# DLRM forward pass: embedding lookups, pairwise dot products, three-layer top network

A Trainium2 kernel in raw Bass, and a series of changes to it. Each change is traced through the code, then its result is given.

The batch is walked in units of 256 samples, each made of two halves of 128; five engine programs run the same unit sequence and are ordered only by counting semaphores. The sync engine loads ids and dense rows, Pool gathers the 19 cold tables by indirect DMA, and the tensor engine looks up the 7 hot tables as one-hot matmuls against a high and a low part of each table. The scalar engine copies transposed rows and lookup sums into `feats`; the tensor engine then multiplies four samples at a time, and the vector and scalar engines copy the diagonal blocks into `gram`. The sync engine stores `gram` to `scratch` and reloads its upper triangle into `z`, with `scratch` and `z` double-buffered by unit parity. `layers` for a unit runs one unit later on the tensor engine, and the scalar engine applies bias and Relu and stores `y`.

## The inputs

The reference program's inputs, by name, type and shape:

~~~text
r_dense_features: float32 [2048, 128]
ids: int32 [2048, 26]
tbl_0: float32 [1000, 128]
tbl_1: float32 [12500, 128]
tbl_2: float32 [12500, 128]
tbl_3: float32 [12500, 128]
tbl_4: float32 [12500, 128]
tbl_5: float32 [1000, 128]
tbl_6: float32 [1250, 128]
tbl_7: float32 [125000, 128]
tbl_8: float32 [1250, 128]
tbl_9: float32 [1000, 128]
tbl_10: float32 [1000, 128]
tbl_11: float32 [1000, 128]
tbl_12: float32 [12500, 128]
tbl_13: float32 [1000, 128]
tbl_14: float32 [1250, 128]
tbl_15: float32 [1250, 128]
tbl_16: float32 [1250, 128]
tbl_17: float32 [1000, 128]
tbl_18: float32 [1000, 128]
tbl_19: float32 [1000, 128]
tbl_20: float32 [12500, 128]
tbl_21: float32 [1250, 128]
tbl_22: float32 [1000, 128]
tbl_23: float32 [12500, 128]
tbl_24: float32 [1250, 128]
tbl_25: float32 [1000, 128]
W_top1: float32 [607, 512]
b_top1: float32 [512]
W_top2: float32 [512, 256]
b_top2: float32 [256]
W_top3: float32 [256, 1]
~~~

## The kernel

This version passes the check below.

~~~python
from contextlib import ExitStack
import concourse.bass as bass
from concourse import mybir
F32 = mybir.dt.float32
F32R = mybir.dt.float32r
I32 = mybir.dt.int32
U32 = mybir.dt.uint32
ALU = mybir.AluOpType
ACT = mybir.ActivationFunctionType
P = 128
SUB = 128
UNIT = 2 * SUB
HOT = (0, 5, 9, 10, 11, 13, 17)
NTAB = 26
NF = NTAB + 1
COLD = tuple(t for t in range(NTAB) if t not in HOT)
ORDER = (0,) + tuple(1 + t for t in COLD) + tuple(1 + t for t in HOT)
NCOLD, NHOT = len(COLD), len(HOT)
NPAIR = NF * (NF - 1) // 2
ZCH = 3
ZP = NPAIR // ZCH
PB = 4
BATCHES = [list(range(k, min(k + PB, NCOLD + 1))) for k in range(0, NCOLD + 1, PB)]
NB = len(BATCHES)
SLOT = 32
QUADS = SUB // 4
GQ = 8
GB = QUADS // GQ
LOW = NF // 2
def pair_rows():
    at, k = {}, P
    for a in range(NF):
        for b in range(a + 1, NF):
            at[a, b] = k
            k += 1
    return [at[min(ORDER[n], ORDER[m]), max(ORDER[n], ORDER[m])] for n in range(NF) for m in range(n + 1, NF)]
def pair_runs():
    runs, at = [], 0
    for n in range(NF - 1):
        m, left = n, NF - 1 - n
        while left:
            k = min(left, ZP - at % ZP)
            runs.append((n, m, at // ZP, at % ZP, k))
            at, m, left = at + k, m + k, left - k
    return runs
RUNS = pair_runs()
def reached(eng, semaphore, value):
    if not isinstance(value, int) or value > 0:
        eng.wait_ge(semaphore, value)
def settle(eng, passed):
    eng.sem_inc(passed, 1)
def dlrm(nc, dense, ids, ids_by_table, tables, W1, b1, W2, b2, W3, out):
    B, D = dense.shape
    H1, H2 = W2.shape
    O1, O2 = H1 // P, H2 // P
    NU = B // UNIT
    GROUPS = O1 + O2 + 1
    CH = {t: -(-tables[t].shape[0] // P) for t in HOT}
    assert len(set(CH.values())) == 1
    NCH = CH[HOT[0]]
    TP = tables[HOT[0]].shape[0] // NCH
    assert TP * NCH == tables[HOT[0]].shape[0] and D == P
    HC = NCH // 2
    PIECES = 2 * NHOT
    scratch = nc.dram_tensor("gram_scratch", [2, NF - 1, NF - 1, UNIT], F32, kind="Internal").ap()
    with ExitStack() as ctx:
        def sb(name, shape, dt=F32):
            return ctx.enter_context(nc.sbuf_tensor(name, shape, dt))
        def ps(name, shape, dt=F32):
            return ctx.enter_context(nc.psum_tensor(name, shape, dt))
        def sem(name):
            return ctx.enter_context(nc.semaphore(name))
        ident = sb("ident", [P, P])
        row_number = sb("row_number", [P, NCH])
        w1 = sb("w1", [P, 1 + ZCH, H1])
        w1_tail = sb("w1_tail", [P, H1])
        w2 = sb("w2", [P, O1, H2])
        w3 = sb("w3", [P, O2])
        bias1 = sb("bias1", [P, O1])
        bias2 = sb("bias2", [P, O2])
        hot_hi = sb("hot_hi", [P, NHOT, NCH, D], F32R)
        hot_lo = sb("hot_lo", [P, NHOT, NCH, D], F32R)
        ids_sb = sb("ids_sb", [P, 2, 2, NTAB], I32)
        rows = sb("rows", [P, 2, 1 + NCOLD, D])
        hot_ids = sb("hot_ids", [P, NHOT, UNIT], I32)
        onehot = sb("onehot", [P, 2, HC, UNIT], F32R)
        feats = sb("feats", [P, 4, SUB, SLOT])
        gram = sb("gram", [P, NF - 1, SUB])
        z = sb("z", [P, 2, ZCH, UNIT])
        h1 = sb("h1", [P, O1, UNIT])
        h2 = sb("h2", [P, O2, UNIT])
        y = sb("y", [1, UNIT])
        turned = ps("turned", [P, 2, PB, P])
        sums = ps("sums", [P, 2, 2 * UNIT])
        quads = ps("quads", [P, 2, GQ, P])
        ident_zero, ident_ready, rownum_ready = sem("ident_zero"), sem("ident_ready"), sem("rownum_ready")
        pad_ready = sem("pad_ready")
        w_loaded = sem("w_loaded")
        w1_merged = sem("w1_merged")
        staged = [sem(f"staged{t}") for t in range(NHOT)]
        hi_ready, hot_ready = sem("hi_ready"), sem("hot_ready")
        sp_passed, pool_passed = sem("sp_passed"), sem("pool_passed")
        ids_loaded = [sem("ids_loaded0"), sem("ids_loaded1")]
        dense_loaded = [sem(f"dense_loaded{a}") for a in range(2)]
        rows_loaded = [[sem(f"rows_loaded{a}_{k}") for k in range(NB)] for a in range(2)]
        hot_ids_loaded = sem("hot_ids_loaded")
        turned_ready, turned_taken = sem("turned_ready"), sem("turned_taken")
        onehot_ready, onehot_used = sem("onehot_ready"), sem("onehot_used")
        sum_ready, sum_taken = sem("sum_ready"), sem("sum_taken")
        quads_ready, quads_taken_v, quads_taken_s = sem("quads_ready"), sem("quads_taken_v"), sem("quads_taken_s")
        gram_stored = sem("gram_stored")
        z_loaded = [sem("z_loaded0"), sem("z_loaded1")]
        out_stored = sem("out_stored")
        def stage(t):
            per_buffer = SUB * SLOT // (NCH * D)
            at = t % per_buffer * NCH * D
            return feats[0:TP, 2 + t // per_buffer, :, :].rearrange("p s f -> p (s f)")[:, at:at + NCH * D]
        def sums_before(u):
            return 2 * NHOT + (NHOT + GROUPS) * (u - 1)
        def features(q, first, count):
            return feats[:, q, :, first:first + count].rearrange("p s f -> p f s")
        block = ctx.enter_context(nc.Block())
        @block.sync
        def _(sp):
            def load_ids(u, par):
                reached(sp, onehot_ready, PIECES * u)
                settle(sp, sp_passed)
                sp.dma_start(hot_ids[0:TP, :, :],
                             ids_by_table[0:NHOT, bass.ds(u * UNIT, UNIT)].unsqueeze(0).to_broadcast([TP, NHOT, UNIT])
                             ).then_inc(hot_ids_loaded, 16)
                for k in range(NB):
                    for a in range(2):
                        reached(sp, rows_loaded[a][k], 16 * sum(f > 0 for f in BATCHES[k]) * (u - 1))
                    settle(sp, sp_passed)
                sp.dma_start(ids_sb[:, par, :, :],
                             ids[bass.ds(u * UNIT, UNIT), :].rearrange("(a p) f -> p a f", p=P)
                             ).then_inc(ids_loaded[par], 16)
            def load_dense(u, a):
                reached(sp, turned_ready, 2 * NB * u - 2 * NB + a * NB + 1)
                settle(sp, sp_passed)
                sp.dma_start(rows[:, a, 0, :], dense[bass.ds(u * UNIT + a * SUB, SUB), :]
                             ).then_inc(dense_loaded[a], 16)
            def step(u, par, j, more):
                if more:
                    load_ids(u + 1, 1 - par)
                reached(sp, z_loaded[par], 16 * len(RUNS) * j)
                settle(sp, sp_passed)
                for a in range(2):
                    if more:
                        load_dense(u + 1, a)
                    reached(sp, quads_taken_v, 2 * GB * u + (a + 1) * GB)
                    reached(sp, quads_taken_s, 2 * GB * u + (a + 1) * GB)
                    settle(sp, sp_passed)
                    for n0, n1 in ((0, LOW), (LOW, NF - 1)):
                        sp.dma_start(scratch[par, n0:n1, n0:, a * SUB:(a + 1) * SUB], gram[n0:n1, n0:, :]
                                     ).then_inc(gram_stored, 16)
                reached(sp, gram_stored, 64 * u + 64)
                settle(sp, sp_passed)
                if not isinstance(u, int) or u > 0:
                    sp.wait_ge(sum_ready, sums_before(u))
                for n, m, c, p, k in RUNS:
                    sp.dma_start(z[p:p + k, par, c, :], scratch[par, n, m:m + k, :]).then_inc(z_loaded[par], 16)
            load_ids(0, 0)
            load_dense(0, 0)
            load_dense(0, 1)
            for t in range(NHOT):
                sp.dma_start(stage(t), tables[HOT[t]].rearrange("(p c) d -> p (c d)", c=NCH)).then_inc(staged[t], 16)
            sp.dma_start(w1[:, 0, :], W1[0:P, :]).then_inc(w_loaded, 16)
            sp.dma_start(w1_tail[:, :], W1[P + NPAIR:2 * P + NPAIR, :]).then_inc(w_loaded, 16)
            sp.dma_start(w1[0:ZP, 1:1 + ZCH, :], W1[P:P + NPAIR, :].rearrange("(c p) n -> p c n", p=ZP)
                         ).then_inc(w_loaded, 16)
            sp.dma_start(w2[:, :, :], W2.rearrange("(c p) n -> p c n", p=P)).then_inc(w_loaded, 16)
            sp.dma_start(w3[:, :], W3).then_inc(w_loaded, 16)
            sp.dma_start(bias1[:, :], b1).then_inc(w_loaded, 16)
            sp.dma_start(bias2[:, :], b2).then_inc(w_loaded, 16)
            step(0, 0, 0, True)
            with sp.Fori(0, (NU - 2) // 2) as i:
                step(2 * i + 1, 1, i, True)
                step(2 * i + 2, 0, i + 1, True)
            step(NU - 1, 1, NU // 2 - 1, False)
        @block.gpsimd
        def _(pool):
            nc.gpsimd.memset(ident[:, :], 0.0).then_inc(ident_zero, 1)
            pool.wait_ge(ident_zero, 1)
            nc.gpsimd.affine_select(out=ident[:, :], in_=ident[:, :], compare_op=ALU.not_equal, fill=1.0, base=0,
                                    pattern=[[-1, P]], channel_multiplier=1).then_inc(ident_ready, 1)
            nc.gpsimd.iota(row_number[:, :], pattern=[[1, NCH]], base=0, channel_multiplier=NCH,
                           allow_small_or_imprecise_dtypes=True).then_inc(rownum_ready, 1)
            def step(u, par, j):
                reached(pool, ids_loaded[par], 16 * j + 16)
                settle(pool, pool_passed)
                for a in range(2):
                    for k, batch in enumerate(BATCHES):
                        reached(pool, turned_ready, 2 * NB * u - 2 * NB + a * NB + k + 1)
                        settle(pool, pool_passed)
                        for f in batch:
                            if f == 0:
                                continue
                            t = COLD[f - 1]
                            nc.gpsimd.indirect_dma_start(
                                out=rows[:, a, f, :], out_offset=None, in_=tables[t],
                                in_offset=bass.IndirectOffsetOnAxis(ap=ids_sb[:, par, a, t:t + 1].bitcast(U32), axis=0),
                            ).then_inc(rows_loaded[a][k], 16)
            step(0, 0, 0)
            with pool.Fori(0, (NU - 2) // 2) as i:
                step(2 * i + 1, 1, i)
                step(2 * i + 2, 0, i + 1)
            step(NU - 1, 1, NU // 2 - 1)
        @block.tensor
        def _(pe):
            def transposes(u, par, a):
                for k, batch in enumerate(BATCHES):
                    if k == 0:
                        pe.wait_ge(dense_loaded[a], 16 * u + 16)
                    pe.wait_ge(rows_loaded[a][k], 16 * sum(f > 0 for f in batch) * (u + 1))
                    reached(pe, turned_taken, 2 * NB * u + a * NB + k - 1)
                    for n, f in enumerate(batch):
                        last = nc.tensor.transpose(turned[:, (a * NB + k) % 2, n, :], rows[:, a, f, :], ident[:, :])
                    last.then_inc(turned_ready, 1)
            def lookups(u, n, bank):
                for t in range(NHOT):
                    reached(pe, sum_taken, n + t - 1)
                    for c2 in range(2):
                        pe.wait_ge(onehot_ready, PIECES * u + 2 * t + c2 + 1)
                        for c in range(HC):
                            chunk = c2 * HC + c
                            nc.tensor.matmul(sums[:, (bank + t) % 2, 0:UNIT], hot_hi[0:TP, t, chunk, :],
                                             onehot[0:TP, c2, c, :], start=(chunk == 0), stop=False)
                            last = nc.tensor.matmul(sums[:, (bank + t) % 2, 0:UNIT], hot_lo[0:TP, t, chunk, :],
                                                    onehot[0:TP, c2, c, :], start=False, stop=(chunk == NCH - 1))
                        last.then_inc(sum_ready if c2 else onehot_used, 1)
            def products(u, par, a):
                q = 2 * par + a
                pe.wait_ge(sum_taken, NHOT if isinstance(u, int) and u == 0 else sums_before(u))
                pe.wait_ge(turned_taken, 2 * NB * u + (a + 1) * NB)
                for b in range(GB):
                    reached(pe, quads_taken_v, 2 * GB * u + a * GB + b - 1)
                    reached(pe, quads_taken_s, 2 * GB * u + a * GB + b - 1)
                    for g in range(GQ):
                        four = feats[:, q, 4 * (b * GQ + g):4 * (b * GQ + g + 1), :]
                        last = nc.tensor.matmul(quads[:, b % 2, g, 0:4 * (NF - 1)], four.rearrange("p s f -> p (s f)"),
                                                four[:, :, 1:NF], start=True, stop=True)
                    last.then_inc(quads_ready, 1)
            def layers(u, par, j, n, bank):
                def group(g, terms):
                    pe.wait_ge(sum_taken, n + g - 1)
                    for k, (lhs, rhs) in enumerate(terms):
                        last = nc.tensor.matmul(sums[0:lhs.shape[1], (bank + g) % 2, 0:UNIT], lhs, rhs,
                                                start=(k == 0), stop=(k == len(terms) - 1))
                    last.then_inc(sum_ready, 1)
                dense_t = feats[:, 2 * par:2 * par + 2, :, 0]
                pe.wait_ge(z_loaded[par], 16 * len(RUNS) * (j + 1))
                for o in range(O1):
                    cols = slice(o * P, (o + 1) * P)
                    group(o, [(w1[:, 0, cols], dense_t)]
                          + [(w1[0:ZP, 1 + c, cols], z[0:ZP, par, c, :]) for c in range(ZCH)])
                pe.wait_ge(sum_taken, n + O1)
                for o in range(O2):
                    group(O1 + o, [(w2[:, c, o * P:(o + 1) * P], h1[:, c, :]) for c in range(O1)])
                pe.wait_ge(sum_taken, n + O1 + O2)
                group(O1 + O2, [(w3[:, c:c + 1], h2[:, c, :]) for c in range(O2)])
            pe.wait_ge(rownum_ready, 1)
            pe.wait_ge(ident_ready, 1)
            pe.wait_ge(hot_ready, NHOT)
            lookups(0, 0, 0)
            transposes(0, 0, 0)
            lookups(1, NHOT, NHOT)
            pe.wait_ge(pad_ready, 2)
            products(0, 0, 0)
            transposes(0, 0, 1)
            products(0, 0, 1)
            pe.wait_ge(w_loaded, 16 * 7)
            pe.wait_ge(w1_merged, 1)
            def step(u, par, j, more):
                n, bank = sums_before(u), sums_before(par) % 2
                transposes(u, par, 0)
                if more:
                    lookups(u + 1, n, bank)
                    n, bank = n + NHOT, bank + NHOT
                products(u, par, 0)
                transposes(u, par, 1)
                layers(u - 1, 1 - par, j - 1 + par, n, bank)
                products(u, par, 1)
            with pe.Fori(0, (NU - 2) // 2) as i:
                step(2 * i + 1, 1, i, True)
                step(2 * i + 2, 0, i + 1, True)
            step(NU - 1, 1, NU // 2 - 1, False)
            n = sums_before(NU - 1) + GROUPS
            layers(NU - 1, 1, NU // 2 - 1, n, n)
        def take_quads(eng, copy, taken, samples, u, a):
            for b in range(GB):
                eng.wait_ge(quads_ready, 2 * GB * u + a * GB + b + 1)
                if b == 0:
                    reached(eng, gram_stored, 64 * u + 32 * a)
                for s in samples:
                    block_s = quads[32 * s:32 * s + NF - 1, b % 2, :, s * (NF - 1):(s + 1) * (NF - 1)]
                    at = 4 * b * GQ + s
                    last = copy(gram[0:NF - 1, :, at:at + 4 * GQ - s:4], block_s.rearrange("p g m -> p m g"))
                last.then_inc(taken, 1)
        @block.vector
        def _(dve):
            nc.vector.memset(feats[:, 0:2, :, NF:SLOT], 0.0).then_inc(pad_ready, 1)
            for t in range(NHOT):
                dve.wait_ge(hi_ready, t + 1)
                nc.vector.tensor_tensor(hot_lo[0:TP, t, :, :].rearrange("p c d -> p (c d)"), stage(t),
                                        hot_hi[0:TP, t, :, :].rearrange("p c d -> p (c d)").bitcast(F32),
                                        ALU.subtract).then_inc(hot_ready, 1)
            dve.wait_ge(hot_ready, NHOT)
            nc.vector.memset(feats[:, 2:4, :, NF:SLOT], 0.0).then_inc(pad_ready, 1)
            def make_onehots(u, n):
                dve.wait_ge(hot_ids_loaded, 16 * u + 16)
                for t in range(NHOT):
                    for c2 in range(2):
                        if c2 == 0:
                            reached(dve, onehot_used, NHOT * u + t)
                        else:
                            reached(dve, sum_ready, n + t)
                        for c in range(HC):
                            chunk = c2 * HC + c
                            last = nc.vector.tensor_scalar(onehot[0:TP, c2, c, :], hot_ids[0:TP, t, :],
                                                           row_number[0:TP, chunk:chunk + 1], None, ALU.is_equal)
                        last.then_inc(onehot_ready, 1)
            def step(u, more):
                if more:
                    make_onehots(u + 1, NHOT if isinstance(u, int) and u == 0 else sums_before(u))
                for a in range(2):
                    take_quads(dve, nc.vector.tensor_copy, quads_taken_v, (0, 1), u, a)
            dve.wait_ge(rownum_ready, 1)
            make_onehots(0, 0)
            step(0, True)
            dve.wait_ge(w_loaded, 16 * 7)
            nc.vector.tensor_tensor(w1[:, 0, :], w1[:, 0, :], w1_tail[:, :], ALU.add).then_inc(w1_merged, 1)
            with dve.Fori(0, (NU - 2) // 2) as i:
                step(2 * i + 1, True)
                step(2 * i + 2, True)
            step(NU - 1, False)
        @block.scalar
        def _(act):
            def take_turned(u, par, a):
                for k, batch in enumerate(BATCHES):
                    act.wait_ge(turned_ready, 2 * NB * u + a * NB + k + 1)
                    nc.scalar.activation(features(2 * par + a, batch[0], len(batch)),
                                         turned[:, (a * NB + k) % 2, 0:len(batch), :], ACT.Copy
                                         ).then_inc(turned_taken, 1)
            def take_lookups(u, par, n, bank):
                for t in range(NHOT):
                    act.wait_ge(sum_ready, n + t + 1)
                    nc.scalar.activation(feats[:, 2 * par:2 * par + 2, :, 1 + NCOLD + t],
                                         sums[:, (bank + t) % 2, 0:UNIT].rearrange("p (a s) -> p a s", a=2), ACT.Copy
                                         ).then_inc(sum_taken, 1)
            def take_layers(u, n, bank):
                def group(g, out_ap, m, func, **more):
                    act.wait_ge(sum_ready, n + g + 1)
                    nc.scalar.activation(out_ap, sums[0:m, (bank + g) % 2, 0:UNIT], func, **more
                                         ).then_inc(sum_taken, 1)
                for o in range(O1):
                    group(o, h1[:, o, :], P, ACT.Relu, bias=bias1[:, o:o + 1])
                for o in range(O2):
                    group(O1 + o, h2[:, o, :], P, ACT.Relu, bias=bias2[:, o:o + 1])
                reached(act, out_stored, 16 * u)
                group(O1 + O2, y[0:1, :], 1, ACT.Copy)
                act.wait_ge(sum_taken, n + GROUPS)
                act.dma_start(out[bass.ds(u * UNIT, UNIT), :].rearrange("n o -> o n"), y[0:1, :]
                              ).then_inc(out_stored, 16)
            def take_products(u, a):
                take_quads(act, lambda o, i: nc.scalar.activation(o, i, ACT.Copy), quads_taken_s, (2, 3), u, a)
            for t in range(NHOT):
                act.wait_ge(staged[t], 16)
                nc.scalar.activation(hot_hi[0:TP, t, :, :].rearrange("p c d -> p (c d)"), stage(t), ACT.Copy
                                     ).then_inc(hi_ready, 1)
            take_lookups(0, 0, 0, 0)
            take_turned(0, 0, 0)
            act.wait_ge(hot_ready, NHOT)
            take_lookups(1, 1, NHOT, NHOT)
            take_products(0, 0)
            take_turned(0, 0, 1)
            take_products(0, 1)
            act.wait_ge(w_loaded, 16 * 7)
            def step(u, par, more):
                n, bank = sums_before(u), sums_before(par) % 2
                take_turned(u, par, 0)
                if more:
                    take_lookups(u + 1, 1 - par, n, bank)
                    n, bank = n + NHOT, bank + NHOT
                take_products(u, 0)
                take_turned(u, par, 1)
                take_layers(u - 1, n, bank)
                take_products(u, 1)
            with act.Fori(0, (NU - 2) // 2) as i:
                step(2 * i + 1, 1, True)
                step(2 * i + 2, 0, True)
            step(NU - 1, 1, False)
            n = sums_before(NU - 1) + GROUPS
            take_layers(NU - 1, n, n)
            act.wait_ge(out_stored, 16 * NU)
def kernel(**inputs):
    import numpy as np
    import concourse.bacc as bacc
    from concourse.bass_utils import run_bass_kernel_spmd as run
    nc = bacc.Bacc("TRN2", target_bir_lowering=False, num_devices=1)
    arrays = {}
    def given(name, a):
        a = np.ascontiguousarray(a)
        arrays[name] = a
        return nc.dram_tensor(name, a.shape, mybir.dt.from_np(a.dtype), kind="ExternalInput").ap()
    B = inputs["r_dense_features"].shape[0]
    dense = given("dense", inputs["r_dense_features"])
    ids = given("ids", inputs["ids"])
    ids_by_table = given("ids_by_table", np.asarray(inputs["ids"]).T[list(HOT)])
    tables = [given(f"table{t}", inputs[f"tbl_{t}"]) for t in range(NTAB)]
    W1 = np.asarray(inputs["W_top1"])
    order = list(range(P)) + pair_rows() + list(range(P + NPAIR, 2 * P + NPAIR))
    W1 = given("W1", W1[order])
    W2 = given("W2", inputs["W_top2"])
    b1, b2, W3 = (given(n, np.asarray(inputs[n]).reshape(-1, P).T) for n in ("b_top1", "b_top2", "W_top3"))
    out = nc.dram_tensor("out", [B, 1], F32, kind="ExternalOutput").ap()
    dlrm(nc, dense, ids, ids_by_table, tables, W1, b1, W2, b2, W3, out)
    return run(nc, [arrays], core_ids=[0]).results[0]["out"]
~~~

## The check

Each version is built for the chip and then run in the instruction-level simulator with its race detector on. The run must end, and the outputs must be finite and agree with the reference within bounds. A version can fail by a data race (a PSUM bank conflict among them), a semaphore race, a deadlock, NaN or inf, wrong values, a read of memory that it has not written, or a refusal by the build. The simulator fills memory that was never written with NaN and refuses most reads of bytes that still belong to an earlier tile.

## Change 1, to the kernel above

~~~diff
--- before.py
+++ after.py
@@ -110,7 +110,7 @@
         quads_ready, quads_taken_v, quads_taken_s = sem("quads_ready"), sem("quads_taken_v"), sem("quads_taken_s")
         gram_stored = sem("gram_stored")
         z_loaded = [sem("z_loaded0"), sem("z_loaded1")]
-        out_stored = sem("out_stored")
+        y_free = sem("y_free")
         def stage(t):
             per_buffer = SUB * SLOT // (NCH * D)
             at = t % per_buffer * NCH * D
@@ -143,8 +143,9 @@
             def step(u, par, j, more):
                 if more:
                     load_ids(u + 1, 1 - par)
-                reached(sp, z_loaded[par], 16 * len(RUNS) * j)
-                settle(sp, sp_passed)
+                if not isinstance(u, int) or u > 0:
+                    sp.wait_ge(sum_ready, sums_before(u))
+                    settle(sp, sp_passed)
                 for a in range(2):
                     if more:
                         load_dense(u + 1, a)
@@ -154,10 +155,8 @@
                     for n0, n1 in ((0, LOW), (LOW, NF - 1)):
                         sp.dma_start(scratch[par, n0:n1, n0:, a * SUB:(a + 1) * SUB], gram[n0:n1, n0:, :]
                                      ).then_inc(gram_stored, 16)
-                reached(sp, gram_stored, 64 * u + 64)
+                sp.wait_ge(gram_stored, 64 * u + 64)
                 settle(sp, sp_passed)
-                if not isinstance(u, int) or u > 0:
-                    sp.wait_ge(sum_ready, sums_before(u))
                 for n, m, c, p, k in RUNS:
                     sp.dma_start(z[p:p + k, par, c, :], scratch[par, n, m:m + k, :]).then_inc(z_loaded[par], 16)
             load_ids(0, 0)
@@ -357,11 +356,11 @@
                     group(o, h1[:, o, :], P, ACT.Relu, bias=bias1[:, o:o + 1])
                 for o in range(O2):
                     group(O1 + o, h2[:, o, :], P, ACT.Relu, bias=bias2[:, o:o + 1])
-                reached(act, out_stored, 16 * u)
+                act.wait_ge(y_free, 16 * u + 16)
                 group(O1 + O2, y[0:1, :], 1, ACT.Copy)
                 act.wait_ge(sum_taken, n + GROUPS)
                 act.dma_start(out[bass.ds(u * UNIT, UNIT), :].rearrange("n o -> o n"), y[0:1, :]
-                              ).then_inc(out_stored, 16)
+                              ).then_inc(y_free, 16)
             def take_products(u, a):
                 take_quads(act, lambda o, i: nc.scalar.activation(o, i, ACT.Copy), quads_taken_s, (2, 3), u, a)
             for t in range(NHOT):
@@ -392,7 +391,7 @@
             step(NU - 1, 1, False)
             n = sums_before(NU - 1) + GROUPS
             take_layers(NU - 1, n, n)
-            act.wait_ge(out_stored, 16 * NU)
+            act.wait_ge(y_free, 16 * NU + 16)
 def kernel(**inputs):
     import numpy as np
     import concourse.bacc as bacc
~~~

The change renames `out_stored` to `y_free`, raises both of its wait values by 16, and replaces the `z_loaded[par]` wait with the `sum_ready` wait, moved ahead of the scratch stores. Two things are to be checked: whether `sum_ready` at `sums_before(u)` proves the earlier reads of `scratch[par]` and `z[:, par]` finished, and whether `y_free` can reach `16 * u + 16` before `take_layers` writes `y`.

`sum_ready` gains 7 from each `lookups` call and `GROUPS` from each `layers` call. `lookups(0)` and `lookups(1)` give 14, and each later step but the last adds `lookups(u + 1)` and `layers(u - 1)`, so `sums_before(u)` includes the last group of `layers(u - 2)`. That call began with `pe.wait_ge(z_loaded[par], 16 * len(RUNS) * (j + 1))`, so the loads reading `scratch[par]` had landed, and its matmuls have read `z[:, par]`. This place holds.

The only line that adds to `y_free` is the `act.dma_start(out...` in `take_layers`. For `u = 0` the wait `act.wait_ge(y_free, 16 * u + 16)` asks for 16 and stands ahead of that DMA in the same scalar program. The count is 0, so the scalar engine stops there, inside its step for unit 1.

It has given 12 to `quads_taken_s`. The tensor engine goes on to `products(1, 1, 1)` and stops at `b = 2`, which needs 8 + 4 + 2 - 1 = 13. The vector engine then waits for `quads_ready` at 15 with 14 given, and the sync engine for `quads_taken_v` at 16 with 14. Nothing can move.

Verdict: it deadlocks.

Result: the version deadlocked.

~~~text
DeadlockException: Deadlock detected!
simulate(): machine quiescent with 39 timeline(s) still parked — deadlock:
  core 0 I-1843: parked on DeviceAcquire { device: Engine { engine: PE, component: WAIT_STAGE }, role: OTHER, parts: DeviceParts { mask: 65535, mode: 0 } }
  core 0 I-1843: parked on SemWait { wait: SyncWait { sync_type: semaphore, id: 140, ant_name: Some("quads_taken_s"), wait_mode: sem_ge_reg, wait_value: None, wait_reg: Some("PE_tmp_1839") }, receive_overhead_ns: 29 }
  core 0 I-1844: parked on DeviceAcquire { device: Engine { engine: PE, component: WAIT_STAGE }, role: OTHER, parts: DeviceParts { mask: 65535, mode: 0 } }
  core 0 I-1845: parked on DeviceAcquire { device: Engine { engine: PE, component: WAIT_STAGE }, role: OTHER, parts: DeviceParts { mask: 65535, mode: 0 } }
[cut]
~~~

## Change 2, to the kernel above

~~~diff
--- before.py
+++ after.py
@@ -100,7 +100,7 @@
         staged = [sem(f"staged{t}") for t in range(NHOT)]
         hi_ready, hot_ready = sem("hi_ready"), sem("hot_ready")
         sp_passed, pool_passed = sem("sp_passed"), sem("pool_passed")
-        ids_loaded = [sem("ids_loaded0"), sem("ids_loaded1")]
+        ids_loaded = sem("ids_loaded")
         dense_loaded = [sem(f"dense_loaded{a}") for a in range(2)]
         rows_loaded = [[sem(f"rows_loaded{a}_{k}") for k in range(NB)] for a in range(2)]
         hot_ids_loaded = sem("hot_ids_loaded")
@@ -119,6 +119,14 @@
             return 2 * NHOT + (NHOT + GROUPS) * (u - 1)
         def features(q, first, count):
             return feats[:, q, :, first:first + count].rearrange("p s f -> p f s")
+        def per_unit(step):
+            def run(eng):
+                step(0, 0)
+                with eng.Fori(0, (NU - 2) // 2) as i:
+                    step(2 * i + 1, 1)
+                    step(2 * i + 2, 0)
+                step(NU - 1, 1)
+            return run
         block = ctx.enter_context(nc.Block())
         @block.sync
         def _(sp):
@@ -134,7 +142,7 @@
                     settle(sp, sp_passed)
                 sp.dma_start(ids_sb[:, par, :, :],
                              ids[bass.ds(u * UNIT, UNIT), :].rearrange("(a p) f -> p a f", p=P)
-                             ).then_inc(ids_loaded[par], 16)
+                             ).then_inc(ids_loaded, 16)
             def load_dense(u, a):
                 reached(sp, turned_ready, 2 * NB * u - 2 * NB + a * NB + 1)
                 settle(sp, sp_passed)
@@ -186,8 +194,8 @@
                                     pattern=[[-1, P]], channel_multiplier=1).then_inc(ident_ready, 1)
             nc.gpsimd.iota(row_number[:, :], pattern=[[1, NCH]], base=0, channel_multiplier=NCH,
                            allow_small_or_imprecise_dtypes=True).then_inc(rownum_ready, 1)
-            def step(u, par, j):
-                reached(pool, ids_loaded[par], 16 * j + 16)
+            def step(u, par):
+                reached(pool, ids_loaded, 16 * u + 16)
                 settle(pool, pool_passed)
                 for a in range(2):
                     for k, batch in enumerate(BATCHES):
@@ -201,11 +209,7 @@
                                 out=rows[:, a, f, :], out_offset=None, in_=tables[t],
                                 in_offset=bass.IndirectOffsetOnAxis(ap=ids_sb[:, par, a, t:t + 1].bitcast(U32), axis=0),
                             ).then_inc(rows_loaded[a][k], 16)
-            step(0, 0, 0)
-            with pool.Fori(0, (NU - 2) // 2) as i:
-                step(2 * i + 1, 1, i)
-                step(2 * i + 2, 0, i + 1)
-            step(NU - 1, 1, NU // 2 - 1)
+            per_unit(step)(pool)
         @block.tensor
         def _(pe):
             def transposes(u, par, a):
~~~

The change merges the two `ids_loaded` semaphores into one counted per unit, and drives the gpsimd steps through a new helper, `per_unit`. Two things are to be checked: whether `ids_loaded` at `16 * u + 16` can be reached only once unit `u`'s own load into `ids_sb` has fully landed, and whether `per_unit` gives `step` the same units and parities as the loop it replaces.

`load_ids(0, 0)` adds the first 16 to `ids_loaded`, `load_ids(1, 1)` the next 16, and Pool's step for unit 0 waits for 16. The second load stands at the top of the sync engine's `step(0, 0, 0, True)`. Its `rows_loaded` waits carry the factor `u - 1` = 0, which `reached` skips. Its `onehot_ready` wait at 14 leads back to Pool only through `ident_ready` and `rownum_ready`, which Pool sets before it waits on `ids_loaded`.

So nothing orders the second load after that wait, or after the first load's landing. Each load spans 128 partitions and arrives as 16 single increments. The Trainium skill's page "DMA: Bandwidth & Descriptors" states that two DMAs in flight on one semaphore can fill each other's count. The 16 can therefore mix both loads, and it does not prove that `ids_sb[:, 0]` is complete.

`per_unit` calls `step(0, 0)`, then `(2 * i + 1, 1)` and `(2 * i + 2, 0)` over `(NU - 2) // 2` trips, then `(NU - 1, 1)`: the replaced calls without `j`. That place holds; the semaphore race remains.

Verdict: it fails with a semaphore race.

Result: the version failed with a semaphore race.

~~~text
SemaphoreRace: SP (I-86) increments semaphore 117:ids_loaded from 16 to 32 and is not ordered after Pool (I-427)'s wait for it >= 16, which can be met by SP (I-59) (incremented it to 16) and also by this update: on hardware the wait may pass after either.
~~~

## Change 3, to the kernel above

~~~diff
--- before.py
+++ after.py
@@ -154,10 +154,8 @@
                     for n0, n1 in ((0, LOW), (LOW, NF - 1)):
                         sp.dma_start(scratch[par, n0:n1, n0:, a * SUB:(a + 1) * SUB], gram[n0:n1, n0:, :]
                                      ).then_inc(gram_stored, 16)
-                reached(sp, gram_stored, 64 * u + 64)
+                sp.wait_ge(gram_stored, 64 * u + 64)
                 settle(sp, sp_passed)
-                if not isinstance(u, int) or u > 0:
-                    sp.wait_ge(sum_ready, sums_before(u))
                 for n, m, c, p, k in RUNS:
                     sp.dma_start(z[p:p + k, par, c, :], scratch[par, n, m:m + k, :]).then_inc(z_loaded[par], 16)
             load_ids(0, 0)
~~~

The change removes the `sum_ready` wait ahead of the loads into `z` and makes the `gram_stored` wait a plain `wait_ge`. Two things are to be checked: whether the waits that remain order the overwrite of `z[:, par]` after the matmuls of `layers(u - 2)` that read it, and whether `gram_stored` at `64 * u + 64` covers every store into `scratch[par]` that those loads read.

`layers(u - 2)` reads `z[:, par]` during the tensor engine's step for unit `u - 1`, and its last group raises `sum_ready` to `sums_before(u)`. The scalar engine answers each sum with one `sum_taken`. `products(u, par, a)` starts with a wait for `sum_taken` at `sums_before(u)`, so its matmuls follow `layers(u - 2)`. Those matmuls raise `quads_ready`, the vector and scalar engines copy and raise `quads_taken_v` and `quads_taken_s`, and the sync engine waits for both at 8u + 8 before the `a = 1` stores. The loads into `z` come after that wait, so they are ordered after the reads without the removed line. Units 0 and 1 have no earlier reader.

Each unit issues two stores for each of two halves, 16 counts apiece, which is 64. No store of unit `u + 1` is issued before this wait, so 64u + 64 needs every store of units 0 to `u` landed. The value is always positive, so `reached` and `wait_ge` emit the same wait. The stores cover rows 0 to 12 from column 0 and rows 13 to 25 from column 13, while `RUNS` reads row `n` only from column `n` on, over both halves.

Verdict: it passes the check.

Result: the version passed the check.

## Change 4, to the kernel above

~~~diff
--- before.py
+++ after.py
@@ -80,7 +80,7 @@
         bias2 = sb("bias2", [P, O2])
         hot_hi = sb("hot_hi", [P, NHOT, NCH, D], F32R)
         hot_lo = sb("hot_lo", [P, NHOT, NCH, D], F32R)
-        ids_sb = sb("ids_sb", [P, 2, 2, NTAB], I32)
+        ids_sb = sb("ids_sb", [P, 2, NTAB], I32)
         rows = sb("rows", [P, 2, 1 + NCOLD, D])
         hot_ids = sb("hot_ids", [P, NHOT, UNIT], I32)
         onehot = sb("onehot", [P, 2, HC, UNIT], F32R)
@@ -100,7 +100,7 @@
         staged = [sem(f"staged{t}") for t in range(NHOT)]
         hi_ready, hot_ready = sem("hi_ready"), sem("hot_ready")
         sp_passed, pool_passed = sem("sp_passed"), sem("pool_passed")
-        ids_loaded = [sem("ids_loaded0"), sem("ids_loaded1")]
+        ids_loaded = sem("ids_loaded")
         dense_loaded = [sem(f"dense_loaded{a}") for a in range(2)]
         rows_loaded = [[sem(f"rows_loaded{a}_{k}") for k in range(NB)] for a in range(2)]
         hot_ids_loaded = sem("hot_ids_loaded")
@@ -119,35 +119,40 @@
             return 2 * NHOT + (NHOT + GROUPS) * (u - 1)
         def features(q, first, count):
             return feats[:, q, :, first:first + count].rearrange("p s f -> p f s")
+        def per_unit(step):
+            def run(eng):
+                step(0, 0)
+                with eng.Fori(0, (NU - 2) // 2) as i:
+                    step(2 * i + 1, 1)
+                    step(2 * i + 2, 0)
+                step(NU - 1, 1)
+            return run
         block = ctx.enter_context(nc.Block())
         @block.sync
         def _(sp):
-            def load_ids(u, par):
+            def load_unit(u):
+                for k in range(NB):
+                    for a in range(2):
+                        reached(sp, rows_loaded[a][k], 16 * sum(f > 0 for f in BATCHES[k]) * u)
+                    settle(sp, sp_passed)
+                sp.dma_start(ids_sb[:, :, :], ids[bass.ds(u * UNIT, UNIT), :].rearrange("(a p) f -> p a f", p=P)
+                             ).then_inc(ids_loaded, 16)
+                for a in range(2):
+                    reached(sp, turned_ready, 2 * NB * u - 2 * NB + a * NB + 1)
+                    settle(sp, sp_passed)
+                    sp.dma_start(rows[:, a, 0, :], dense[bass.ds(u * UNIT + a * SUB, SUB), :]
+                                 ).then_inc(dense_loaded[a], 16)
                 reached(sp, onehot_ready, PIECES * u)
                 settle(sp, sp_passed)
                 sp.dma_start(hot_ids[0:TP, :, :],
                              ids_by_table[0:NHOT, bass.ds(u * UNIT, UNIT)].unsqueeze(0).to_broadcast([TP, NHOT, UNIT])
                              ).then_inc(hot_ids_loaded, 16)
-                for k in range(NB):
-                    for a in range(2):
-                        reached(sp, rows_loaded[a][k], 16 * sum(f > 0 for f in BATCHES[k]) * (u - 1))
-                    settle(sp, sp_passed)
-                sp.dma_start(ids_sb[:, par, :, :],
-                             ids[bass.ds(u * UNIT, UNIT), :].rearrange("(a p) f -> p a f", p=P)
-                             ).then_inc(ids_loaded[par], 16)
-            def load_dense(u, a):
-                reached(sp, turned_ready, 2 * NB * u - 2 * NB + a * NB + 1)
-                settle(sp, sp_passed)
-                sp.dma_start(rows[:, a, 0, :], dense[bass.ds(u * UNIT + a * SUB, SUB), :]
-                             ).then_inc(dense_loaded[a], 16)
             def step(u, par, j, more):
                 if more:
-                    load_ids(u + 1, 1 - par)
+                    load_unit(u + 1)
                 reached(sp, z_loaded[par], 16 * len(RUNS) * j)
                 settle(sp, sp_passed)
                 for a in range(2):
-                    if more:
-                        load_dense(u + 1, a)
                     reached(sp, quads_taken_v, 2 * GB * u + (a + 1) * GB)
                     reached(sp, quads_taken_s, 2 * GB * u + (a + 1) * GB)
                     settle(sp, sp_passed)
@@ -158,11 +163,10 @@
                 settle(sp, sp_passed)
                 if not isinstance(u, int) or u > 0:
                     sp.wait_ge(sum_ready, sums_before(u))
+                settle(sp, sp_passed)
                 for n, m, c, p, k in RUNS:
                     sp.dma_start(z[p:p + k, par, c, :], scratch[par, n, m:m + k, :]).then_inc(z_loaded[par], 16)
-            load_ids(0, 0)
-            load_dense(0, 0)
-            load_dense(0, 1)
+            load_unit(0)
             for t in range(NHOT):
                 sp.dma_start(stage(t), tables[HOT[t]].rearrange("(p c) d -> p (c d)", c=NCH)).then_inc(staged[t], 16)
             sp.dma_start(w1[:, 0, :], W1[0:P, :]).then_inc(w_loaded, 16)
@@ -186,8 +190,8 @@
                                     pattern=[[-1, P]], channel_multiplier=1).then_inc(ident_ready, 1)
             nc.gpsimd.iota(row_number[:, :], pattern=[[1, NCH]], base=0, channel_multiplier=NCH,
                            allow_small_or_imprecise_dtypes=True).then_inc(rownum_ready, 1)
-            def step(u, par, j):
-                reached(pool, ids_loaded[par], 16 * j + 16)
+            def step(u, par):
+                reached(pool, ids_loaded, 16 * u + 16)
                 settle(pool, pool_passed)
                 for a in range(2):
                     for k, batch in enumerate(BATCHES):
@@ -199,13 +203,9 @@
                             t = COLD[f - 1]
                             nc.gpsimd.indirect_dma_start(
                                 out=rows[:, a, f, :], out_offset=None, in_=tables[t],
-                                in_offset=bass.IndirectOffsetOnAxis(ap=ids_sb[:, par, a, t:t + 1].bitcast(U32), axis=0),
+                                in_offset=bass.IndirectOffsetOnAxis(ap=ids_sb[:, a, t:t + 1].bitcast(U32), axis=0),
                             ).then_inc(rows_loaded[a][k], 16)
-            step(0, 0, 0)
-            with pool.Fori(0, (NU - 2) // 2) as i:
-                step(2 * i + 1, 1, i)
-                step(2 * i + 2, 0, i + 1)
-            step(NU - 1, 1, NU // 2 - 1)
+            per_unit(step)(pool)
         @block.tensor
         def _(pe):
             def transposes(u, par, a):
~~~

The change gives `ids_sb` one buffer and one semaphore, and merges `load_ids` and `load_dense` into `load_unit`, which issues the `hot_ids` load last. Two things are to be checked: whether the `rows_loaded` waits cover every gather reading `ids_sb` before it is overwritten, and whether the `turned_ready` waits ahead of the `hot_ids` load can be met before `lookups` for that same unit runs.

Pool's gathers are the readers of `ids_sb`. A unit issues 3 per half in batch 0 and 4 in each of the other four batches, every one counted by 16 on its `rows_loaded[a][k]`. `load_unit(u)` waits for 16 times that number times `u` on all ten semaphores, so all gathers of units 0 to `u - 1` have landed before `ids_sb` is overwritten. Those gathers also follow Pool's earlier `ids_loaded` wait, so the single semaphore is safe. This place holds.

`load_unit(1)` runs at the top of the sync engine's step for unit 0. Ahead of the `hot_ids` load it waits for `turned_ready` at 10 - 10 + 0 + 1 = 1 and then at 10 - 10 + 5 + 1 = 6. The tensor engine's order is `lookups(0, 0, 0)`, `transposes(0, 0, 0)`, `lookups(1, NHOT, NHOT)`, and only later `transposes(0, 0, 1)`. The first transposes bring the count to 5.

The circle closes there. `lookups(1, ...)` waits for `onehot_ready` at 15. The vector engine's `make_onehots` for unit 1 waits for `hot_ids_loaded` at 32. That load stands behind `turned_ready` at 6, and the sixth increment belongs to `transposes(0, 0, 1)`, behind the stuck lookups.

Verdict: it deadlocks.

Result: the version deadlocked.

~~~text
DeadlockException: Deadlock detected!
simulate(): machine quiescent with 49 timeline(s) still parked — deadlock:
  core 0 I-1204: parked on DeviceAcquire { device: Engine { engine: PE, component: WAIT_STAGE }, role: OTHER, parts: DeviceParts { mask: 65535, mode: 0 } }
  core 0 I-1204: parked on SemWait { wait: SyncWait { sync_type: semaphore, id: 133, ant_name: Some("onehot_ready"), wait_mode: sem_ge_imm, wait_value: Some(15), wait_reg: None }, receive_overhead_ns: 29 }
  core 0 I-1205: parked on DeviceAcquire { device: Engine { engine: PE, component: WAIT_STAGE }, role: OTHER, parts: DeviceParts { mask: 65535, mode: 0 } }
  core 0 I-1206: parked on DeviceAcquire { device: Engine { engine: PE, component: WAIT_STAGE }, role: OTHER, parts: DeviceParts { mask: 65535, mode: 0 } }
[cut]
~~~
